# Finer-grained loading and splitting of the last adjacency tiles (FINE raised from 3 to 6)

A Trainium2 kernel in raw Bass, reviewed for correctness before it was run.

## The reference

~~~python
import numpy as np
import jax
import jax.numpy as jnp
def _softmax(x, axis=-1):
    return jax.nn.softmax(x, axis=axis)
def _gelu(x):
    return jax.nn.gelu(x, approximate=True)
def _silu(x):
    return jax.nn.silu(x)
def _sigmoid(x):
    return jax.nn.sigmoid(x)
def _layernorm(x, axis=-1, eps=1e-05):
    m = jnp.mean(x, axis=axis, keepdims=True)
    v = jnp.var(x, axis=axis, keepdims=True)
    return (x - m) / jnp.sqrt(v + eps)
def _scatter_add(tgt, idx, src, axis=0):
    return tgt.at[idx].add(src)
def _segment_sum(src, seg, n):
    return jax.ops.segment_sum(src, seg, n)
kernel_name = 'mk_adj_resnorm_d1_adj_r2_49085e'
def setup_inputs(seed: int=0):
    np.random.seed(seed)
    _w = jnp.asarray
    def _rec_inputs():
        import jax
        import jax.numpy as jnp
        _gk = jax.random.key(seed)
        x = -0.0006008 + 1.001 * jax.random.normal(jax.random.fold_in(_gk, 1), (8192, 128), jnp.float32)
        _a = jax.random.bernoulli(jax.random.fold_in(_gk, 2), 0.000976562, (8192, 8192))
        _a = jnp.logical_or(_a, jnp.eye(8192, dtype=bool))
        _af = _a.astype(jnp.float32)
        _af = _af * jax.random.uniform(jax.random.fold_in(_gk, 3), (8192, 8192), jnp.float32, 0.05, 1)
        adj = _af
        return (x, adj)
    x, adj = _rec_inputs()
    def _L0_gnn_setup():
        import jax, jax.numpy as jnp
        import numpy as np
        N = 5000
        F = 128
        key = jax.random.key(seed)
        k1, k2 = jax.random.split(key)
        x = jax.random.normal(k1, (N, F), dtype=jnp.float32)
        A = jax.random.uniform(k2, (N, N), dtype=jnp.float32)
        W = jnp.ones((F,), dtype=jnp.float32)
        return {'input': x, 'A': A, 'W': W}
    _L0_gnn_all = _L0_gnn_setup()
    _L0_gnn_in = {k: v for k, v in _L0_gnn_all.items() if k in ('W',)}
    del _L0_gnn_all
    return {'x': x, 'adj': adj, 'L0_gnn_W': _L0_gnn_in['W']}
def reference(x, adj, L0_gnn_W):
    import jax
    import jax.numpy as jnp
    def _L0_gnn_ref(input, A, W):
        import jax, jax.numpy as jnp
        import numpy as np
        N = 5000
        F = 128
        hidden = input * W
        return A @ hidden
    x = _layernorm(x + _L0_gnn_ref(x, adj, L0_gnn_W), axis=-1)
    return x
_drawn_inputs = setup_inputs
def setup_inputs(seed=0):
    import zlib
    import numpy as np
    out = dict(_drawn_inputs(seed))
    spreads = {'L0_gnn_W': (1.0, 0.2)}
    factors = {}
    for name, (base, spread) in spreads.items():
        noise = np.random.default_rng([zlib.crc32(name.encode()), seed]).standard_normal(out[name].shape)
        drawn = base * np.exp(spread * noise) if base else spread * noise
        out[name] = jnp.asarray(drawn.astype(out[name].dtype))
    for name, factor in factors.items():
        out[name] = (out[name] * factor).astype(out[name].dtype)
    return out
~~~

## The kernel before

This version passed the check below.

~~~python
from contextlib import ExitStack
import concourse.bass as bass
from concourse import mybir
F32 = mybir.dt.float32
F32R = mybir.dt.float32r
ALU = mybir.AluOpType
ACT = mybir.ActivationFunctionType
P = 128
ROWS = 512
CHUNKS = 4
FINE = 3
RING = 4
EPS = 1e-5
COPY_AFTER = 2
TURN_AFTER = 2
STATS_AFTER = 6
ROOT_AFTER = 8
NORM_AFTER = 9
STORE_AFTER = 15
def resnorm_program(nc, x, adj, w, ident, out):
    _, NC, F = x.shape
    TILES = adj.shape[0]
    TPG = NC // CHUNKS
    GROUPS = TILES // TPG
    BLOCKS = ROWS // P
    LAPS = TPG // RING
    assert F == P and TPG % RING == 0 and GROUPS * ROWS == NC * P
    def steps(g, k):
        if not (isinstance(g, int) and g == GROUPS - 1 and k >= TPG - FINE):
            return [(slice(0, CHUNKS), g * TPG + (k + 1))]
        made = g * TPG + (TPG - FINE) + (k - (TPG - FINE)) * CHUNKS
        return [(slice(c, c + 1), made + c + 1) for c in range(CHUNKS)]
    def is_fine(chunks):
        return chunks.stop - chunks.start < CHUNKS
    with ExitStack() as ctx:
        def sb(name, shape, dt=F32):
            return ctx.enter_context(nc.sbuf_tensor(name, shape, dt))
        def sem(name):
            return ctx.enter_context(nc.semaphore(name))
        x_sb = sb("x_sb", [P, NC, F])
        h_hi = sb("h_hi", [P, NC, F], F32R)
        h_lo = sb("h_lo", [P, NC, F], F32R)
        h_full = sb("h_full", [P, 2, CHUNKS, F])
        w_sb = sb("w_sb", [P, F])
        ident_sb = sb("ident_sb", [P, P])
        raw = sb("raw", [P, RING, CHUNKS, ROWS])
        a_hi = sb("a_hi", [P, RING, CHUNKS, ROWS], F32R)
        a_lo = sb("a_lo", [P, RING, CHUNKS, ROWS], F32R)
        yT = sb("yT", [P, ROWS])
        z = sb("z", [P, BLOCKS, F])
        stats = sb("stats", [P, BLOCKS, 6])
        mean = sb("mean", [P, BLOCKS])
        gap = sb("gap", [P, BLOCKS])
        within = sb("within", [P, BLOCKS])
        var = sb("var", [P, BLOCKS])
        root = sb("root", [P, BLOCKS])
        rstd0 = sb("rstd0", [P, BLOCKS])
        newton = sb("newton", [P, BLOCKS])
        rstd = sb("rstd", [P, BLOCKS])
        o_sb = sb("o_sb", [P, BLOCKS, F])
        sums = ctx.enter_context(nc.psum_tensor("sums", [P, 2, ROWS], F32))
        turned = ctx.enter_context(nc.psum_tensor("turned", [P, BLOCKS, F], F32))
        consts_then_rows = sem("consts_then_rows")
        x_loaded = [sem(f"x_loaded{i}") for i in range(2)]
        tile_loaded = [sem(f"tile_loaded{s}") for s in range(RING)]
        chunk_loaded = [[sem(f"chunk_loaded{t}_{c}") for c in range(CHUNKS)] for t in range(FINE)]
        h_made = sem("h_made")
        h_hi_made = sem("h_hi_made")
        h_lo_made = sem("h_lo_made")
        hi_made = sem("hi_made")
        lo_made = sem("lo_made")
        tile_used = sem("tile_used")
        sums_copied = sem("sums_copied")
        sums_turned = sem("sums_turned")
        z_made = sem("z_made")
        vec_step = sem("vec_step")
        var_made = sem("var_made")
        root_made = sem("root_made")
        rows_made = sem("rows_made")
        CONSTS = 2 * 16
        STATS_STEPS = 1 + BLOCKS + 6
        VEC_STEPS = STATS_STEPS + 4
        block = ctx.enter_context(nc.Block())
        @block.sync
        def _(sp):
            def load(g, k):
                slot = k % RING
                for chunks, _ in steps(g, k):
                    signal = chunk_loaded[k - (TPG - FINE)][chunks.start] if is_fine(chunks) else tile_loaded[slot]
                    sp.dma_start(raw[:, slot, chunks], adj[g * TPG + k, :, chunks]).then_inc(signal, 16)
            def store(g, b0=0, b1=BLOCKS):
                sp.wait_ge(rows_made, g * BLOCKS + b1)
                sp.dma_start(out[g, :, b0:b1], o_sb[:, b0:b1]).then_inc(consts_then_rows, 16)
            sp.dma_start(w_sb[:, :], w[:, :].to_broadcast([P, F])).then_inc(consts_then_rows, 16)
            sp.dma_start(ident_sb[:, :], ident).then_inc(consts_then_rows, 16)
            for k in range(TPG):
                cs = slice(k * CHUNKS, (k + 1) * CHUNKS)
                if k >= 2:
                    sp.wait_ge(h_made, k - 1)
                sp.dma_start(x_sb[:, cs], x[:, cs]).then_inc(x_loaded[k % 2], 16)
                if k >= RING:
                    sp.wait_ge(lo_made, k - RING + 1)
                load(0, k)
            def later_group(g):
                for k in range(TPG):
                    sp.wait_ge(lo_made, g * TPG + (k - RING + 1))
                    load(g, k)
                    if k == STORE_AFTER:
                        store(g - 1)
            with sp.Fori(1, GROUPS - 1) as g:
                later_group(g)
            later_group(GROUPS - 1)
            store(GROUPS - 1, 0, BLOCKS // 2)
            store(GROUPS - 1, BLOCKS // 2, BLOCKS)
            sp.wait_ge(consts_then_rows, CONSTS + 16 * (GROUPS + 1))
        @block.scalar
        def _(act):
            def split_tile(g, k):
                slot = k % RING
                if not (isinstance(g, int) and g == 0 and k < RING):
                    act.wait_ge(tile_used, g * TPG + (k - RING + 1))
                for chunks, _ in steps(g, k):
                    if is_fine(chunks):
                        act.wait_ge(chunk_loaded[k - (TPG - FINE)][chunks.start], 16)
                    else:
                        act.wait_ge(tile_loaded[slot], (g * LAPS + (k // RING + 1)) * 16)
                    act.activation(a_hi[:, slot, chunks], raw[:, slot, chunks], ACT.Copy).then_inc(hi_made, 1)
            def copy_sums(g, bank):
                act.wait_ge(tile_used, (g + 1) * TPG)
                act.activation(yT[:, :], sums[:, bank], ACT.Copy).then_inc(sums_copied, 1)
            def take_root(g):
                act.wait_ge(var_made, g + 1)
                act.activation(root[:, :], var[:, :], ACT.Sqrt).then_inc(root_made, 1)
            act.activation(root[0:1, 0:1], nc.const_aps.tensor(1.0, (1, 1), F32), ACT.Sqrt)
            for k in range(TPG):
                cs = slice(k * CHUNKS, (k + 1) * CHUNKS)
                act.wait_ge(h_made, k + 1)
                act.activation(h_hi[:, cs], h_full[:, k % 2], ACT.Copy).then_inc(h_hi_made, 1)
                split_tile(0, k)
            def later_group(g):
                for k in range(TPG):
                    split_tile(g, k)
                    if k == COPY_AFTER:
                        copy_sums(g - 1, (g - 1) % 2)
                    if k == ROOT_AFTER:
                        take_root(g - 1)
            with act.Fori(1, GROUPS - 1) as g:
                later_group(g)
            later_group(GROUPS - 1)
            copy_sums(GROUPS - 1, (GROUPS - 1) % 2)
            take_root(GROUPS - 1)
        @block.gpsimd
        def _(pool):
            for k in range(TPG):
                cs = slice(k * CHUNKS, (k + 1) * CHUNKS)
                pool.wait_ge(h_hi_made, k + 1)
                pool.tensor_tensor(h_lo[:, cs], h_full[:, k % 2], h_hi[:, cs].bitcast(F32),
                                   ALU.subtract).then_inc(h_lo_made, 1)
        @block.vector
        def _(vec):
            def split_tile(g, k):
                slot = k % RING
                for chunks, made in steps(g, k):
                    vec.wait_ge(hi_made, made)
                    vec.tensor_tensor(a_lo[:, slot, chunks], raw[:, slot, chunks],
                                      a_hi[:, slot, chunks].bitcast(F32), ALU.subtract).then_inc(lo_made, 1)
            def residual(g):
                done = g * VEC_STEPS
                vec.wait_ge(sums_turned, g + 1)
                vec.tensor_tensor(z[:, :, :], turned[:, :, :], x_sb[:, bass.ds(g * BLOCKS, BLOCKS)],
                                  ALU.add).then_inc(vec_step, 1)
                vec.wait_ge(vec_step, done + 1)
                for b in range(BLOCKS // 2):
                    vec.bn_stats(stats[:, b], z[:, b]).then_inc(vec_step, 1)
            def variance(g):
                done = g * VEC_STEPS
                for b in range(BLOCKS // 2, BLOCKS):
                    vec.bn_stats(stats[:, b], z[:, b]).then_inc(vec_step, 1)
                vec.wait_ge(vec_step, done + (1 + BLOCKS))
                vec.tensor_tensor(mean[:, :], stats[:, :, 1], stats[:, :, 4], ALU.add).then_inc(vec_step, 1)
                vec.tensor_tensor(gap[:, :], stats[:, :, 1], stats[:, :, 4], ALU.subtract).then_inc(vec_step, 1)
                vec.tensor_tensor(within[:, :], stats[:, :, 2], stats[:, :, 5], ALU.add).then_inc(vec_step, 1)
                vec.wait_ge(vec_step, done + (4 + BLOCKS))
                vec.tensor_scalar(mean[:, :], mean[:, :], 0.5, None, ALU.mult).then_inc(vec_step, 1)
                vec.tensor_tensor(gap[:, :], gap[:, :], gap[:, :], ALU.mult).then_inc(vec_step, 1)
                vec.tensor_scalar(within[:, :], within[:, :], 1.0 / F, EPS, ALU.mult, ALU.add)\
                   .then_inc(vec_step, 1)
                vec.wait_ge(vec_step, done + (7 + BLOCKS))
                vec.scalar_tensor_tensor(out=var[:, :], in0=gap[:, :], scalar=0.25, in1=within[:, :],
                                         op0=ALU.mult, op1=ALU.add).then_inc(var_made, 1)
            def factor(g):
                done = g * VEC_STEPS + STATS_STEPS
                vec.wait_ge(root_made, g + 1)
                vec.reciprocal(rstd0[:, :], root[:, :]).then_inc(vec_step, 1)
                vec.wait_ge(vec_step, done + 1)
                vec.scalar_tensor_tensor(out=newton[:, :], in0=rstd0[:, :], scalar=-0.5, in1=rstd0[:, :],
                                         op0=ALU.mult, op1=ALU.mult).then_inc(vec_step, 1)
                vec.wait_ge(vec_step, done + 2)
                vec.tensor_tensor(newton[:, :], newton[:, :], var[:, :], ALU.mult).then_inc(vec_step, 1)
                vec.wait_ge(vec_step, done + 3)
                vec.scalar_tensor_tensor(out=rstd[:, :], in0=newton[:, :], scalar=1.5, in1=rstd0[:, :],
                                         op0=ALU.add, op1=ALU.mult).then_inc(vec_step, 1)
            def rows(g):
                vec.wait_ge(vec_step, (g + 1) * VEC_STEPS)
                vec.wait_ge(consts_then_rows, CONSTS + 16 * g)
                for b in range(BLOCKS):
                    vec.tensor_scalar(o_sb[:, b], z[:, b], mean[:, b:b + 1], rstd[:, b:b + 1],
                                      ALU.subtract, ALU.mult).then_inc(rows_made, 1)
            def hidden(k):
                cs = slice(k * CHUNKS, (k + 1) * CHUNKS)
                vec.wait_ge(x_loaded[k % 2], 16 * (k // 2 + 1))
                if k >= 2:
                    vec.wait_ge(h_lo_made, k - 1)
                vec.tensor_tensor(h_full[:, k % 2], x_sb[:, cs],
                                  w_sb[:, :].unsqueeze(1).to_broadcast([P, CHUNKS, F]),
                                  ALU.mult).then_inc(h_made, 1)
            vec.wait_ge(consts_then_rows, CONSTS)
            hidden(0)
            for k in range(TPG):
                if k + 1 < TPG:
                    hidden(k + 1)
                split_tile(0, k)
            def later_group(g):
                for k in range(TPG):
                    split_tile(g, k)
                    if k == STATS_AFTER:
                        residual(g - 1)
                    if k == STATS_AFTER + 1:
                        variance(g - 1)
                    if k == NORM_AFTER:
                        factor(g - 1)
                    if k == NORM_AFTER + 1:
                        rows(g - 1)
            with vec.Fori(1, GROUPS - 1) as g:
                later_group(g)
            later_group(GROUPS - 1)
            residual(GROUPS - 1)
            variance(GROUPS - 1)
            factor(GROUPS - 1)
            rows(GROUPS - 1)
        @block.tensor
        def _(pe):
            def products(g, k, bank):
                slot = k % RING
                for chunks, made in steps(g, k):
                    pe.wait_ge(hi_made, made)
                    for c in range(chunks.start, chunks.stop):
                        pe.matmul(sums[:, bank], h_hi[:, k * CHUNKS + c], a_hi[:, slot, c],
                                  start=(k == 0 and c == 0), stop=False)
                        pe.matmul(sums[:, bank], h_lo[:, k * CHUNKS + c], a_hi[:, slot, c],
                                  start=False, stop=False)
                    pe.wait_ge(lo_made, made)
                    for c in range(chunks.start, chunks.stop):
                        mm = pe.matmul(sums[:, bank], h_hi[:, k * CHUNKS + c], a_lo[:, slot, c],
                                       start=False, stop=(k == TPG - 1 and c == CHUNKS - 1))
                mm.then_inc(tile_used, 1)
            def turn(g):
                pe.wait_ge(sums_copied, g + 1)
                for b in range(BLOCKS):
                    t = pe.transpose(turned[:, b], yT[:, b * P:(b + 1) * P], ident_sb[:, :])
                t.then_inc(sums_turned, 1)
            for k in range(TPG):
                pe.wait_ge(h_lo_made, k + 1)
                products(0, k, 0)
            pe.wait_ge(consts_then_rows, CONSTS)
            def later_group(g):
                for k in range(TPG):
                    products(g, k, g % 2)
                    if k == TURN_AFTER:
                        turn(g - 1)
            with pe.Fori(1, GROUPS - 1) as g:
                later_group(g)
            later_group(GROUPS - 1)
            turn(GROUPS - 1)
def kernel(x, adj, L0_gnn_W):
    import numpy as np
    import concourse.bacc as bacc
    from concourse.bass_utils import run_bass_kernel_spmd
    n, f = x.shape
    groups, chunks = n // ROWS, n // P
    arrays = {
        "x_l": np.ascontiguousarray(np.asarray(x).reshape(chunks, P, f).transpose(1, 0, 2)),
        "adj_l": np.ascontiguousarray(
            np.asarray(adj).reshape(groups, ROWS, chunks // CHUNKS, CHUNKS, P).transpose(0, 2, 4, 3, 1)
        ).reshape(groups * chunks // CHUNKS, P, CHUNKS, ROWS),
        "w_l": np.asarray(L0_gnn_W).reshape(1, f),
        "ident_l": np.eye(P, dtype=np.float32),
    }
    nc = bacc.Bacc("TRN2", target_bir_lowering=False, num_devices=1)
    aps = [nc.dram_tensor(name, a.shape, F32, kind="ExternalInput").ap() for name, a in arrays.items()]
    out = nc.dram_tensor("out_l", [groups, P, ROWS // P, f], F32, kind="ExternalOutput").ap()
    resnorm_program(nc, *aps, out)
    r = run_bass_kernel_spmd(nc, [arrays], core_ids=[0])
    return r.results[0]["out_l"].transpose(0, 2, 1, 3).reshape(n, f)
~~~

## The change

The kernel streams the adjacency matrix in 1 MiB tiles through a four-slot ring. It splits each tile into high and low float32r parts and accumulates three products per chunk in PSUM, then applies the residual and layer norm per 512-row group. In the last group the final tiles are loaded, split and multiplied one 128-column chunk at a time, so that the engines follow the last DMAs closely and the tail after the final byte is short. The change extends this chunk-wise treatment from the last three tiles to the last six.

~~~diff
--- before.py
+++ after.py
@@ -7,9 +7,9 @@
 ACT = mybir.ActivationFunctionType
 P = 128
 ROWS = 512
 CHUNKS = 4
-FINE = 3
+FINE = 6
 RING = 4
 EPS = 1e-5
 COPY_AFTER = 2
 TURN_AFTER = 2
~~~

## The check

The check is the build for the chip, then a run in the instruction-level simulator with its race detector on. The run must end, and the outputs must be finite and agree with the reference within bounds. The ways it can end:

A. it passes
B. a data race: two accesses to the same memory (SBUF, PSUM or DRAM) that nothing orders, a PSUM bank conflict among them
C. a semaphore race: a wait that different increments can meet, or an increment or clear that is not ordered with a wait and can change what the wait sees
D. deadlock or hang: instructions wait on each other for ever, whether the build finds the cycle, the simulator stops, or the run times out
E. NaN or inf turns up in an output or on the way
F. wrong values: finite, but they differ from the reference by more than the check allows
G. a read of memory that was never written or still holds another tile's data, or an access out of bounds
H. the build refuses the kernel: no space, an operand or instruction that the hardware rules do not allow, or a check of the builder such as low-precision accumulation
I. the chip stops the program with an error

## The review, before the run

Sizes: NC = 64, CHUNKS = 4, TPG = 16, GROUPS = 16, RING = 4, LAPS = 4. In group 15 the fine tiles were k = 13..15 and are now k = 10..15.

**Step counts.** For fine tiles `steps` gives `made = g * TPG + (TPG - FINE) + (k - (TPG - FINE)) * CHUNKS`, which is 250 + 4(k − 10), plus c + 1. ScalarE and VectorE each increment `hi_made` and `lo_made` once per step. Tile 9 ends at 250, tile 10 covers 251..254, tile 11 covers 255..258, and tile 15 ends at 274. Waits that take `made` from `steps` match: VectorE and TensorE on `hi_made`, TensorE on `lo_made`.

**The raw ring (least trust).** SP guards slot reuse with `sp.wait_ge(lo_made, g * TPG + (k - RING + 1))`. This formula assumes that tile k − RING and all before it gave one increment each. With FINE = 3 the last guarded tile was 15 − 4 = 11, still coarse, so it held. Now tiles 10 and 11 are fine and lie inside the guarded range.

- k = 13 waits for 250. Tile 9 is complete, so this is safe.
- k = 14 reuses slot 2, which held tile 10. It waits for 251, which only says that chunk 0 of tile 10 was subtracted; 254 is needed. SP then issues four DMAs into `raw[:, 2, 0..3]`. Those for chunks 1..3 are unordered with ScalarE's `act.activation(a_hi[:, slot, chunks], raw[:, slot, chunks], ACT.Copy)` and VectorE's `vec.tensor_tensor(a_lo[:, slot, chunks], raw[:, slot, chunks], ...)` on tile 10.
- k = 15 reuses slot 3, which held tile 11. It waits for 252, while tile 11 produces 255..258. None of tile 11 is known to be split, or even loaded. The new writes are unordered with tile 11's reads and with its own load DMAs. The DMA page of the Trainium skill says DMAs on the same queue or engine are not ordered without a completion wait.

No other wait closes this. Within the last group, SP's load path waits on nothing but `lo_made`. The `tile_used` wait in ScalarE's `split_tile` protects `a_hi` and `a_lo`, not `raw`. `chunk_loaded` is waited on only by ScalarE. A DMA backlog might let the old data be read in time, so values could come out right, but no happens-before edge exists.

**Checked and safe.**
- `a_hi` and `a_lo` reuse: `tile_used` is incremented once per tile, after the chunk loop. Tile 14 waits for 251 of these, so tile 10's products are done. VectorE inherits that order through `hi_made`.
- `chunk_loaded`: `range(FINE)` gives 6 × 4 semaphores, the index k − 10 stays in 0..5, and each is used once with 16. The total is 44 named semaphores.
- `tile_loaded`: in group 15 only k < 10 uses it, and the count (60 + k // 4 + 1) × 16 matches the loads made per slot.
- Earlier groups and the `Fori` bodies take the coarse path, with one increment per tile.
- PSUM: `sums` alternates banks by g % 2, and `turned` is ordered by `sums_copied` and `sums_turned`. The change does not touch either.
- Start and stop flags: k == 0 starts, and k == 15 with c == 3 stops. Chunk order is the same.
- Tail: `copy_sums` waits for `tile_used` 256, which still counts tiles. `vec_step`, `var_made`, `root_made` and `rows_made` are unchanged.
- Deadlock: the SP thresholds 251 and 252 are too low rather than too high, and every other threshold is reached.
- SBUF and PSUM use and dtypes are as in the passing version, whose fine tiles already use the one-chunk operand shapes.

**Remedy.** Wait for the last `made` of `steps(g, k - RING)`, or keep FINE ≤ RING.

Chances: A 4%, B 89%, C 2%, D 1%, E 0.5%, F 2%, G 0.5%, H 0.5%, I 0.5%.

Forecast: B

## The result

The version failed with a data race.

~~~text
RaceCondition: Single-core race (core 0)
WRITE(raw) without proper synchronization with prior op READ(raw) which is DVE instruction #564, but this WRITE is only synchronized with DVE instructions through #563. The current op is SDMA packets on HWDGE queue of SP (qSPDynamicHW) engines 0,1,2,3,4,5,6,7,8,9,10,11,12,13,14,15 (#299 on engine 0).
Prior Instruction I-911 : DVE TensorTensor wait:S[hi_made]>=252 out=[dt.float32r@a_lo_set+4608:[[8192, 128], [1, 512]]] in=[dt.float32@raw_set+4608:[[8192, 128], [1, 512]], dt.float32@a_hi_set+4608:[[8192, 128], [1, 512]]] op=AluOpType.subtract  update:S[lo_made]++1
Current Instruction I-307 :  SP DMACopy out=[dt.float32@raw_set+4608:[[8192, 128], [1, 512]]] in=[dt.float32@adj_l_set+66585088:[[2048, 128], [1, 512]]] queue=qSPDynamicHW mode=Copy oob_is_err=True cce_op=AluOpType.bypass single_packet=False ant_dge_precooked=True  update:S[chunk_loaded4_1]+=16
~~~

## Why

The fault is in SP's ring guard, `sp.wait_ge(lo_made, g * TPG + (k - RING + 1))`, once `FINE = 6` moves chunk-wise tiles into the range it guards. The guard counts one `lo_made` increment per tile. VectorE's `split_tile` gives one increment per entry of `steps(g, k)`, which is four for a fine tile.

With TPG = 16 and RING = 4, the last group (g = 15) has fine tiles k = 10..15. Tile 9 ends at `lo_made` = 250. Tile 10 produces 251..254 and tile 11 produces 255..258.

- At k = 13 the guard waits for 250. Tile 9 is finished, so the reuse is sound.
- At k = 14 the guard waits for 251. That orders SP only behind chunk 0 of tile 10, which used the same slot 2.
- At k = 15 the guard waits for 252. Tile 11, the earlier tenant of slot 3, needs 258.

The tool message is the k = 14 case. A partition row of `raw` holds 4 × 4 × 512 = 8192 elements, and 4608 = 2 × 2048 + 512, so both operands are slot 2, chunk 1. The earlier reader carries `wait:S[hi_made]>=252`, which is tile 10, chunk 1. The writer carries `chunk_loaded4_1`, so k − 10 = 4 and c = 1. Its source offset 66585088 is 254 × 262144 + 512, which is tile 15 × 16 + 14, chunk 1.

SP therefore issues all four chunk loads of tile 14 after 251. The chunk 0 load is ordered behind the one subtract of tile 10 that reads the same bytes. The chunk 1 load is not: the message says the write is synchronized only through #563, while the reader is #564.

By the same counts, chunks 2 and 3 are unordered too, and so are ScalarE's `act.activation(a_hi[:, slot, chunks], raw[:, slot, chunks], ACT.Copy)` reads of chunks 1..3. At k = 15 all of tile 11's reads are unordered with the new loads, and nothing orders tile 11's own loads with them either. The run stopped at the first report, so none of these further pairs was shown.

`FINE = 3` passed because the latest guarded tile, 15 − 4 = 11, was still coarse. Fine tiles stay out of the guarded range exactly while FINE ≤ RING.

No repair is shown. One that keeps FINE at 6 (not run) is to take the threshold in `later_group` from the function that defines the increments:

`sp.wait_ge(lo_made, steps(g, k - RING)[-1][1])`

At k = 14 this gives 254 and at k = 15 it gives 258. For every coarse tile, including negative k − RING and the `Fori` trips, `steps` returns the old value. `lo_made` at the final step also covers ScalarE's reads, because each subtract first waits for `hi_made` of its own step. It covers the old loads as well, because ScalarE waits for each chunk's load before it splits it. The waits can be met: tiles 10 and 11 are loaded earlier in SP's order, and their split needs `tile_used` of at most 248. This restores the missing order and does not merely quiet the checker.

`FINE = 4` would also keep the old formula right (not run), but it gives up part of the change. The `chunk_loaded` array, the `tile_used` waits and the PSUM handling have nothing to do with the fault.

The evidence does not settle whether values would have come out wrong in the simulator, since the race detector ended the run first.

## On a chip

It can do harm on a chip: a load of tile 14 or 15 may land between ScalarE's read and VectorE's read of the same chunk, or before both, which gives silently wrong sums. This rests on the code, which has no wait between them, and on the Trainium skill's "Trainium Architecture — The Big Picture", which says that the engines run in parallel and synchronize only through semaphores. How often the timing would hit is not shown.

## The review in hindsight

The review named the fault, the letter and the exact place. The deciding step was to set the guard's threshold beside the increments per tile: "It waits for 251, which only says that chunk 0 of tile 10 was subtracted; 254 is needed." The tool's message is that case, with tile 10, chunk 1 as the reader and tile 14, chunk 1 as the writer.

It also checked that nothing else closed the gap, noting that the `tile_used` wait "protects `a_hi` and `a_lo`, not `raw`". Its worse case at k = 15 follows from the same counts, but the run did not reach a report of it. Its two remedies agree with the arithmetic. No real flaw stands out.

## What to carry to other kernels

When a change makes some steps signal more often, recompute every wait on that semaphore, including waits in other engines that derive the threshold from their own formula. For a ring, evaluate the guard at the tile RING steps back and ask whether that tile now has several increments. A threshold that is too low need not hang; it can let a load overwrite a slot still being read. Take thresholds from the same function that defines the increments, and check that the value used is the last increment of the tile being replaced.
